# Sharing the convolution's Toeplitz ring loads between the SP and ACT DMA queues

A Trainium2 kernel in raw Bass, reviewed for correctness before it was run.

## The reference

~~~python
import numpy as np
import jax
import jax.numpy as jnp
def _softmax(x, axis=-1):
    return jax.nn.softmax(x, axis=axis)
def _gelu(x):
    return jax.nn.gelu(x, approximate=True)
def _silu(x):
    return jax.nn.silu(x)
def _sigmoid(x):
    return jax.nn.sigmoid(x)
def _layernorm(x, axis=-1, eps=1e-05):
    m = jnp.mean(x, axis=axis, keepdims=True)
    v = jnp.var(x, axis=axis, keepdims=True)
    return (x - m) / jnp.sqrt(v + eps)
def _scatter_add(tgt, idx, src, axis=0):
    return tgt.at[idx].add(src)
def _segment_sum(src, seg, n):
    return jax.ops.segment_sum(src, seg, n)
kernel_name = 'mk_hybrid_d1_jaxref_r4_97bbbd'
def setup_inputs(seed: int=0):
    np.random.seed(seed)
    _w = jnp.asarray
    def _L0_attn_a_setup():
        import jax, jax.numpy as jnp
        import numpy as np
        B, L, D = (2, 512, 256)
        H = 16
        HD = D // H
        WINDOW = 64
        def _window_mask(seq_len, window_size, dtype):
            half = window_size // 2
            i = jnp.arange(seq_len)[:, None]
            j = jnp.arange(seq_len)[None, :]
            allowed = jnp.abs(i - j) <= half
            return jnp.where(allowed, jnp.zeros((), dtype), jnp.asarray(-jnp.inf, dtype))
        key = jax.random.key(seed)
        k1, k2, k3 = jax.random.split(key, 3)
        s = 0.02
        return {'x': jax.random.normal(k1, (B, L, D), dtype=jnp.float32), 'w_qkv': jax.random.normal(k2, (D, 3 * D), dtype=jnp.float32) * s, 'b_qkv': jnp.zeros((3 * D,), dtype=jnp.float32), 'w_out': jax.random.normal(k3, (D, D), dtype=jnp.float32) * s, 'b_out': jnp.zeros((D,), dtype=jnp.float32)}
    _L0_attn_a_in = _L0_attn_a_setup()
    def _L0_attn_b_setup():
        import jax, jax.numpy as jnp
        import numpy as np
        B, L, H, N = (16, 256, 256, 64)
        def _s4_block(x, log_dt, A_real_log, A_imag, C_real, C_imag, D, W_out, b_out):
            Lq = x.shape[1]
            dt = jnp.exp(log_dt)
            A = -jnp.exp(A_real_log) + 1j * A_imag
            C = C_real + 1j * C_imag
            dtA = dt[:, None] * A
            coef = C * (jnp.exp(dtA) - 1.0) / A
            vand = jnp.exp(dtA[:, :, None] * jnp.arange(Lq, dtype=jnp.float32))
            kern = 2.0 * jnp.einsum('hn,hnl->hl', coef, vand).real
            n = 2 * Lq
            k_f = jnp.fft.rfft(kern, n=n)
            u_f = jnp.fft.rfft(x, n=n, axis=1)
            y = jnp.fft.irfft(u_f * k_f.T[None], n=n, axis=1)[:, :Lq, :]
            y = jax.nn.gelu(y + x * D)
            z = y @ W_out + b_out
            a, g = jnp.split(z, 2, axis=-1)
            return a * jax.nn.sigmoid(g)
        key = jax.random.key(seed)
        k = jax.random.split(key, 8)
        x = jax.random.normal(k[0], (B, L, H), dtype=jnp.float32)
        log_dt = np.log(0.001) + jax.random.uniform(k[1], (H,), dtype=jnp.float32) * (np.log(0.1) - np.log(0.001))
        A_real_log = jnp.log(0.5 * jnp.ones((H, N), dtype=jnp.float32))
        A_imag = jnp.pi * jnp.broadcast_to(jnp.arange(N, dtype=jnp.float32), (H, N))
        C_real = jax.random.normal(k[2], (H, N), dtype=jnp.float32) * 0.5 ** 0.5
        C_imag = jax.random.normal(k[3], (H, N), dtype=jnp.float32) * 0.5 ** 0.5
        D = jax.random.normal(k[4], (H,), dtype=jnp.float32)
        W_out = jax.random.normal(k[5], (H, 2 * H), dtype=jnp.float32) / np.sqrt(H)
        b_out = jnp.zeros((2 * H,), dtype=jnp.float32)
        return dict(x=x, log_dt=log_dt, A_real_log=A_real_log, A_imag=A_imag, C_real=C_real, C_imag=C_imag, D=D, W_out=W_out, b_out=b_out)
    _L0_attn_b_in = _L0_attn_b_setup()
    def _L0_ffn_setup():
        import jax, jax.numpy as jnp
        import numpy as np
        BLOCK = 16
        _GRID = jnp.array([0.0, 0.5, 1.0, 1.5, 2.0, 3.0, 4.0, 6.0], dtype=jnp.float32)
        _MID = jnp.array([0.25, 0.75, 1.25, 1.75, 2.5, 3.5, 5.0], dtype=jnp.float32)
        def fp4_quant_dequant(x):
            shape = x.shape
            xb = x.reshape(shape[:-1] + (shape[-1] // BLOCK, BLOCK))
            scale = jnp.max(jnp.abs(xb), axis=-1, keepdims=True) / 6.0
            scale = jnp.maximum(scale, jnp.float32(1e-12))
            xn = xb / scale
            idx = jnp.searchsorted(_MID, jnp.abs(xn))
            q = _GRID[idx] * jnp.sign(xn) * scale
            return q.reshape(shape)
        def fp4_linear(x, w):
            xq = fp4_quant_dequant(x)
            wq = fp4_quant_dequant(w)
            return jnp.einsum('bsk,nk->bsn', xq, wq)
        key = jax.random.key(seed)
        k1, k2, k3, k4 = jax.random.split(key, 4)
        H, I = (256, 704)
        x = jax.random.normal(k1, (4, 1024, H), dtype=jnp.float32)
        w_gate = jax.random.normal(k2, (I, H), dtype=jnp.float32) * 0.02
        w_up = jax.random.normal(k3, (I, H), dtype=jnp.float32) * 0.02
        w_down = jax.random.normal(k4, (H, I), dtype=jnp.float32) * 0.02
        return {'x': x, 'w_gate': w_gate, 'w_up': w_up, 'w_down': w_down}
    _L0_ffn_in = _L0_ffn_setup()
    _d = {'L0_attn_a_x': _L0_attn_a_in['x'], 'L0_attn_a_w_qkv': _L0_attn_a_in['w_qkv'], 'L0_attn_a_b_qkv': _L0_attn_a_in['b_qkv'], 'L0_attn_a_w_out': _L0_attn_a_in['w_out'], 'L0_attn_a_b_out': _L0_attn_a_in['b_out'], 'L0_attn_b_log_dt': _L0_attn_b_in['log_dt'], 'L0_attn_b_A_real_log': _L0_attn_b_in['A_real_log'], 'L0_attn_b_A_imag': _L0_attn_b_in['A_imag'], 'L0_attn_b_C_real': _L0_attn_b_in['C_real'], 'L0_attn_b_C_imag': _L0_attn_b_in['C_imag'], 'L0_attn_b_D': _L0_attn_b_in['D'], 'L0_attn_b_W_out': _L0_attn_b_in['W_out'], 'L0_attn_b_b_out': _L0_attn_b_in['b_out'], 'L0_ffn_w_gate': _L0_ffn_in['w_gate'], 'L0_ffn_w_up': _L0_ffn_in['w_up'], 'L0_ffn_w_down': _L0_ffn_in['w_down']}
    _x0 = _d['L0_attn_a_x']
    _d['L0_attn_a_x'] = jax.random.normal(jax.random.fold_in(jax.random.key(seed), 1), (4, 1024, 256), dtype=_x0.dtype)
    del _x0
    return _d
def reference(L0_attn_a_x, L0_attn_a_w_qkv, L0_attn_a_b_qkv, L0_attn_a_w_out, L0_attn_a_b_out, L0_attn_b_log_dt, L0_attn_b_A_real_log, L0_attn_b_A_imag, L0_attn_b_C_real, L0_attn_b_C_imag, L0_attn_b_D, L0_attn_b_W_out, L0_attn_b_b_out, L0_ffn_w_gate, L0_ffn_w_up, L0_ffn_w_down):
    def _L0_attn_a_ref(x, w_qkv, b_qkv, w_out, b_out):
        import jax, jax.numpy as jnp
        import numpy as np
        B, L, D = (2, 512, 256)
        H = 16
        HD = D // H
        WINDOW = 64
        def _window_mask(seq_len, window_size, dtype):
            half = window_size // 2
            i = jnp.arange(seq_len)[:, None]
            j = jnp.arange(seq_len)[None, :]
            allowed = jnp.abs(i - j) <= half
            return jnp.where(allowed, jnp.zeros((), dtype), jnp.asarray(-jnp.inf, dtype))
        b, l, d = x.shape
        qkv = x @ w_qkv + b_qkv
        qkv = qkv.reshape(b, l, 3, H, HD)
        q = jnp.transpose(qkv[:, :, 0], (0, 2, 1, 3))
        k = jnp.transpose(qkv[:, :, 1], (0, 2, 1, 3))
        v = jnp.transpose(qkv[:, :, 2], (0, 2, 1, 3))
        scale = 1.0 / np.sqrt(HD)
        scores = jnp.einsum('bhqd,bhkd->bhqk', q, k) * scale
        scores = scores + _window_mask(l, WINDOW, scores.dtype)[None, None]
        attn = jax.nn.softmax(scores, axis=-1)
        out = jnp.einsum('bhqk,bhkd->bhqd', attn, v)
        out = jnp.transpose(out, (0, 2, 1, 3)).reshape(b, l, d)
        return out @ w_out + b_out
    def _L0_attn_b_ref(x, log_dt, A_real_log, A_imag, C_real, C_imag, D, W_out, b_out):
        import jax, jax.numpy as jnp
        import numpy as np
        B, L, H, N = (16, 256, 256, 64)
        def _s4_block(x, log_dt, A_real_log, A_imag, C_real, C_imag, D, W_out, b_out):
            Lq = x.shape[1]
            dt = jnp.exp(log_dt)
            A = -jnp.exp(A_real_log) + 1j * A_imag
            C = C_real + 1j * C_imag
            dtA = dt[:, None] * A
            coef = C * (jnp.exp(dtA) - 1.0) / A
            vand = jnp.exp(dtA[:, :, None] * jnp.arange(Lq, dtype=jnp.float32))
            kern = 2.0 * jnp.einsum('hn,hnl->hl', coef, vand).real
            n = 2 * Lq
            k_f = jnp.fft.rfft(kern, n=n)
            u_f = jnp.fft.rfft(x, n=n, axis=1)
            y = jnp.fft.irfft(u_f * k_f.T[None], n=n, axis=1)[:, :Lq, :]
            y = jax.nn.gelu(y + x * D)
            z = y @ W_out + b_out
            a, g = jnp.split(z, 2, axis=-1)
            return a * jax.nn.sigmoid(g)
        return _s4_block(x, log_dt, A_real_log, A_imag, C_real, C_imag, D, W_out, b_out)
    def _L0_ffn_ref(x, w_gate, w_up, w_down):
        import jax, jax.numpy as jnp
        import numpy as np
        BLOCK = 16
        _GRID = jnp.array([0.0, 0.5, 1.0, 1.5, 2.0, 3.0, 4.0, 6.0], dtype=jnp.float32)
        _MID = jnp.array([0.25, 0.75, 1.25, 1.75, 2.5, 3.5, 5.0], dtype=jnp.float32)
        def fp4_quant_dequant(x):
            shape = x.shape
            xb = x.reshape(shape[:-1] + (shape[-1] // BLOCK, BLOCK))
            scale = jnp.max(jnp.abs(xb), axis=-1, keepdims=True) / 6.0
            scale = jnp.maximum(scale, jnp.float32(1e-12))
            xn = xb / scale
            idx = jnp.searchsorted(_MID, jnp.abs(xn))
            q = _GRID[idx] * jnp.sign(xn) * scale
            return q.reshape(shape)
        def fp4_linear(x, w):
            xq = fp4_quant_dequant(x)
            wq = fp4_quant_dequant(w)
            return jnp.einsum('bsk,nk->bsn', xq, wq)
        gate = fp4_linear(x, w_gate)
        y = fp4_linear(x, w_up)
        h = jax.nn.silu(gate) * y
        return fp4_linear(h, w_down)
    x = L0_attn_a_x
    x = x + _L0_attn_a_ref(_layernorm(x, axis=-1), L0_attn_a_w_qkv, L0_attn_a_b_qkv, L0_attn_a_w_out, L0_attn_a_b_out)
    x = x + _L0_ffn_ref(_layernorm(x, axis=-1), L0_ffn_w_gate, L0_ffn_w_up, L0_ffn_w_down)
    x = x + _L0_attn_b_ref(_layernorm(x, axis=-1), L0_attn_b_log_dt, L0_attn_b_A_real_log, L0_attn_b_A_imag, L0_attn_b_C_real, L0_attn_b_C_imag, L0_attn_b_D, L0_attn_b_W_out, L0_attn_b_b_out)
    x = x + _L0_ffn_ref(_layernorm(x, axis=-1), L0_ffn_w_gate, L0_ffn_w_up, L0_ffn_w_down)
    return x
_drawn_inputs = setup_inputs
def setup_inputs(seed=0):
    import zlib
    import numpy as np
    out = dict(_drawn_inputs(seed))
    spreads = {'L0_attn_a_b_qkv': (0.0, 0.1),
     'L0_attn_a_b_out': (0.0, 0.1),
     'L0_attn_b_A_real_log': (-0.6931471824645996, 0.2),
     'L0_attn_b_b_out': (0.0, 0.1)}
    factors = {'L0_attn_a_w_qkv': 3.796}
    for name, (base, spread) in spreads.items():
        noise = np.random.default_rng([zlib.crc32(name.encode()), seed]).standard_normal(out[name].shape)
        drawn = base * np.exp(spread * noise) if base else spread * noise
        out[name] = jnp.asarray(drawn.astype(out[name].dtype))
    for name, factor in factors.items():
        out[name] = (out[name] * factor).astype(out[name].dtype)
    return out
~~~

## The kernel before

This version passed the check below.

Parts that the change does not touch are left out, as marked.

~~~python
from contextlib import ExitStack
import numpy as np
import concourse.bass as bass
from concourse import mybir
F32 = mybir.dt.float32
BF16 = mybir.dt.bfloat16
I32 = mybir.dt.int32
ALU = mybir.AluOpType
ACT = mybir.ActivationFunctionType
AX = mybir.AxisListType
P = 128
BATCH, SEQ, D = 4, 1024, 256
DT = D // P
TPB = SEQ // P
NT = BATCH * TPB
HEADS, HD = 16, 16
HALF_WINDOW = 32
QW = 32
KW = QW + 2 * HALF_WINDOW
WPT = P // QW
QT = 64
KT = QT + 2 * HALF_WINDOW
TPT = P // QT
VC = HD + 1
FIRST_REGION = 48128
FF = 704
FFT = -(-FF // P)
BLOCK = 16
XB, HB = D // BLOCK, FF // BLOCK
WB = HB + XB
WN = FF + D
AHEAD = 4
DOWN = 4
LAY = 9
WSTEPS = NT + AHEAD
WIDE = 512
NARROW = FF - WIDE
WQUADS = 8
VALS, PARTS, TURNS = 4, 2, 3
MODES = 64
CH = 64
CPT = P // CH
SUB = CH // 2
NCHUNK = SEQ // CH
LA, LB = 32, 32
HC = 16
GN = HC * LB
GCH = D // HC
ROW = SEQ + P
TW = SEQ + CH
G, RING, INNER = 2, 8, 6
CPB = 8
EPS = 1e-5
NEG = -1e30
TWO22 = float(2 ** 22)
CLAMP = 1.5 * TWO22
TIE = 1.0 - 2.0 ** -22
MAGIC = 1.5 * 2 ** 23
TWO_PI = 6.283184
ONES = float(np.array([0x3F803F80], np.uint32).view(np.float32)[0])
B_QKV, B_OUT, B_S4 = 0, 3 * D, 4 * D
LEAD = 7
DENSE = 12
FILL = 3
UNITS = 4 * NT
OVER = 31
RODE = NT + 5 - OVER - AHEAD - 1
HALVES = NT // 4
LAST = NT - 6
class Signals(dict):
# ... lines 71 to 73 left out
    def __missing__(self, name):
        self[name] = self.ctx.enter_context(self.nc.semaphore(name))
# ... lines 76 to 82 left out
def hybrid_block_kernel(nc, a, out):
    pe, act, dve, pool, sp = nc.tensor, nc.scalar, nc.vector, nc.gpsimd, nc.sync
    with ExitStack() as ctx:
        s = Signals(nc, ctx)
        def sb(name, shape, dt, where=ctx):
            return where.enter_context(nc.sbuf_tensor(name, shape, dt))
        def dram(name, shape, dt):
            return nc.dram_tensor(name, shape, dt, kind="Internal").ap()
        banks = ctx.enter_context(nc.psum_tensor("banks", [P, 8, 512], F32))
# ... lines 92 to 112 left out
        f1_nbias = sb("f1_nbias", [P, NT], F32)
        kern_rev = dram("kern_rev", [2, D, ROW], BF16)
        qk_rows = dram("qk_rows", [2, 2, 2, HEADS, HD, SEQ // 2], BF16)
        v_rows = dram("v_rows", [BATCH, SEQ + 2 * HALF_WINDOW, HEADS * VC], F32)
# ... lines 117 to 155 left out
        with ExitStack() as own:
            y = sb("s4_y", [P, NT, D], F32, own)
            yT = [sb(f"s4_yT{i}", [P, 2, DT, P], BF16, own) for i in range(2)]
            sg = [sb(f"s4_sg{i}", [P, D], F32, own) for i in range(2)]
            T_outer = [sb(f"s4_t{i}", [P, G, ROW], BF16, own) for i in range(INNER, RING)]
        sb("first_region", [P, FIRST_REGION], mybir.dt.int8)
        PT = 3
        with ExitStack() as own:
# ... lines 164 to 166 left out
            Q = sb("q_stack", [P, HEADS // 2, SEQ], BF16, own)
            K = sb("k_stack", [P, 2, HEADS // 2, SEQ + 2 * HALF_WINDOW], BF16, own)
# ... lines 169 to 178 left out
        with ExitStack() as own:
            X = sb("s4_x", [P, D, CPT, TPB * BATCH, 2], BF16, own)
            T = [sb(f"s4_t{i}", [P, G, ROW], BF16, own) for i in range(INNER)] + T_outer
# ... lines 182 to 184 left out
        B_ST, B_AV, B_O, B_X, B_QK, B_G = 2, 3, 4, 5, 6, 7
        B_GATE, B_UP, B_GU, B_Z, B_Y, B_D, B_MAG = 0, 1, 2, 3, 4, 5, 6
        mag = banks[:, B_MAG:B_MAG + 2, :].rearrange("p b n -> p (b n)")
        def doubling(g):
            t = T[g % RING]
            if g % 2:
                return t[0:CH, :, SUB:SUB + TW], t[CH:P, :, 0:TW]
            return t[CH:P, :, 0:TW], t[0:CH, :, SUB:SUB + TW]
        def step_of(c):
            f, k = divmod(c, WSTEPS)
# ... lines 195 to 206 left out
        STEPS = range(-LEAD, NT + 5)
        LAG = 8
# ... lines 209 to 212 left out
        WJOBS = [(r, min(P, FF - r * P)) for r in range(FFT)] + [(r, P) for r in range(DT)]
        WQ_SCALE, WQ_ABS, WQ_ROUND, WQ_TURN, WQ_HIGH, WQ_LOW = 3, 4, 7, (9, 12), (10, 13), (11, 14)
# ... lines 215 to 237 left out
        def sp_program():
            for i in range(8):
                sp.dma_start(x[:, 4 * i:4 * i + 4, :], xin[:, 4 * i:4 * i + 4, :]).then_inc(s[f"x_in{i}"], 16)
                if i == 0:
# ... lines 242 to 246 left out
                    sp.wait_ge(s["b_split"], 1)
                    for src, o, n in ((0, B_QKV, 6), (6, B_OUT, 2), (8, B_S4, 4)):
                        for k in range(3):
                            sp.dma_start(b_rows[k, o:o + P * n].rearrange("(p c) -> p c", c=n), bpart[:, k, src:src + n]
                                         ).then_inc(s["b_out"], 16)
                    sp.dma_start(dvec[:], a["D"].rearrange("(o n) -> o n", o=1).to_broadcast([3, D])).then_inc(s["d_in"], 16)
# ... lines 253 to 265 left out
            for v in range(2):
                sp.dma_start(kern_rev[v, :, SEQ:ROW].rearrange("(p c) z -> p c z", p=P),
                             zb[:, 0:2 * P].rearrange("p (c z) -> p c z", c=2)).then_inc(s["kern_pad"], 16)
            sp.wait_ge(s["par_moved"], 1)
            for j, name in enumerate(("C_real", "C_imag")):
                for dup in range(2):
                    sp.dma_start(par[:, j, :, dup, :], a[name].rearrange("(t p) n -> p t n", p=P)
                                 ).then_inc(s["par_in"], 16)
            for i, src in ((3, a["w_out"]), (4, a["w_s4"][:, 0:D]), (5, a["w_s4"][:, D:2 * D])):
                sp.wait_ge(s["w_low"], i - 2)
                sp.dma_start(plain[i - 3][:], src.rearrange("(t p) n -> p t n", p=P)).then_inc(s[f"plain_in{i - 3}"], 16)
            for k in STEPS:
                for u in range(4):
                    sp_slot(k, u, 4 * (k + LEAD) + u)
        def sp_slot(k, u, slot):
            p = k + LEAD - 1
            if u == 0 and 0 <= p < NT:
# ... lines 283 to 287 left out
                if p % 4 == 3:
# ... lines 289 to 293 left out
                    for w in range(2):
                        for c in range(DT):
                            for v in range(2):
                                dst = qk_rows[half % 2, w, v, 8 * c:8 * c + 8].rearrange("h d t -> (h d) t")
                                sp.dma_start(dst, qk[:, w, c, v, :]).then_inc(s["qk_out"], 16)
            p = k + LEAD - 2
            if u == 0 and 0 <= p < NT and p % 4 == 3:
# ... lines 301 to 307 left out
                for w in range(2):
                    for even in range(2):
                        for r, v in enumerate(((0, 1, 0), (0, 0, 1))[w]):
                            src = qk_rows[h, w, v].rearrange("(s e) d t -> e d s t", e=2)[even]
                            p0, c0 = 64 * even + 16 * r, h * (SEQ // 2) + w * HALF_WINDOW
                            dst = Q[p0:p0 + 16] if w == 0 else K[p0:p0 + 16, (half // 2) % 2]
                            sp.dma_start(dst[:, :, c0:c0 + SEQ // 2], src).then_inc(s[f"stacked{h}"], 16)
            n = k - 1
            if u == 2 and 0 <= n < NT:
# ... lines 317 to 326 left out
            if u == 3 and 0 <= n < NT:
# ... lines 328 to 332 left out
                if n == 0:
                    sp.wait_ge(s["v_edge"], 16 * 8)
                src = v_rows[b]
                src = bass.AP(tensor=src.tensor, offset=src.offset + t * P * HEADS * VC,
                              ap=[[HEADS * VC, KT], [QT * HEADS * VC, TPT], [1, HEADS * VC]])
                sp.dma_start(vw[n % 2][:], src).then_inc(s[f"v_win{n % 2}"], 16)
            w, j = wq_at(slot + 5)
            if j == 0:
# ... lines 341 to 350 left out
            if j == 7:
                sp.wait_ge(s["kern_low"], c + 1)
                for v in range(2):
                    dst = kern_rev[v, c * HC:(c + 1) * HC, 0:SEQ].rearrange("h (a b) -> a h b", b=LB)
                    sp.dma_start(dst, kh[c % 2][:, v, :].rearrange("p (h b) -> p h b", b=LB)
                                 ).then_inc(s[f"kern_out{c % 2}"], 16)
        def wq_loaded(w):
            return 32 * (w + 1) if w < FFT else 32 * FFT + 16 * (w + 1 - FFT)
        def pool_program():
# ... lines 360 to 393 left out
            for k in range(RODE, NT + DOWN + 2):
                if k == RODE:
                    pool_f1_rstd(NT // TPB - 1, settle)
                pool_feed(0, k, step)
            pool.wait_ge(s["conv"], D // G)
            pool_clear(1)
            for k in range(-AHEAD - 2, NT + 3):
                pool_feed(1, k, step)
        def pool_setup(settle, signal):
# ... lines 403 to 412 left out
            for r in range(0, HEADS, 4):
                for p0 in (32, 96):
                    yield settle(pool.memset(words[p0:p0 + 32, r:r + 4, HALF_WINDOW // 2:(HALF_WINDOW + SEQ) // 2], ONES))
            for b in range(2):
                for e in (0, SEQ + HALF_WINDOW):
# ... lines 418 to 462 left out
                pool_rstd(n, 4 + n % 2, "sp_aggr", "sp_rstd", step)
        def pool_f1_rstd(g, settle):
            n = slice(g * TPB, (g + 1) * TPB)
            pool.wait_ge(s["f1_aggr"], (g + 1) * TPB)
            settle(pool.tensor_scalar(f1_rstd[:, n], f1_mv[:, n, 1], EPS, None, ALU.add))
            settle(pool.tensor_tensor(f1_rstd[:, n], f1_rstd[:, n], mhalf[:].to_broadcast([P, TPB]), ALU.pow))
            settle(pool.tensor_tensor(f1_nbias[:, n], f1_mv[:, n, 0], f1_rstd[:, n], ALU.mult))
            pool.tensor_scalar(f1_nbias[:, n], f1_nbias[:, n], -1.0, None, ALU.mult).then_inc(s["f1_rstd"], 1)
        def pool_low(c):
            f, k, cols = step_of(c)
            st = ffn[f]["st"][c % PARTS]
            pool.wait_ge(s["f_high"], c + 1)
            pool.tensor_tensor(st[:, 1, cols], ffn[f]["val"][c % VALS][:, cols], st[:, 0, cols], ALU.subtract
                               ).then_inc(s["f_low"], 1)
        def pool_rstd(n, slot, aggr, done, step):
            pool.wait_ge(s[aggr], n % NT + 1)
            if done == "f_rstd" and n >= NT + 2:
                pool.wait_ge(s["f_norm"], n - 1)
            if done == "sp_rstd" and n >= 2:
                pool.wait_ge(s["sp_norm"], n - 1)
            pool.tensor_scalar(rstd[:, slot, :], mv[:, slot, 1:2], EPS, None, ALU.add).then_inc(s["pool_step"], 1)
            pool.wait_ge(s["pool_step"], step.up())
            if done == "at_rstd":
                pool.tensor_tensor(rstd[:, slot, :], rstd[:, slot, :], mhalf[:], ALU.pow).then_inc(s[done], 1)
                return
            pool.tensor_tensor(rstd[:, slot, :], rstd[:, slot, :], mhalf[:], ALU.pow).then_inc(s["pool_step"], 1)
            pool.wait_ge(s["pool_step"], step.up())
            pool.tensor_scalar(nbias[:, slot, :], mv[:, slot, 0:1], rstd[:, slot, :], -1.0, ALU.mult, ALU.mult
                               ).then_inc(s[done], 1)
        def pool_wq(slot):
            w, j = wq_at(slot)
            if j == WQ_ROUND:
                r, rows = WJOBS[w]
                n = 2 * D if w < FFT else FF
                nb = n // BLOCK
                mag = wq_mag[0:rows, 0:n].rearrange("p (n k) -> p n k", k=BLOCK)
                pool.wait_ge(s["wq_quant"], w + 1)
                pool.tensor_tensor(mag, mag, wq_sc[0:rows, 0:nb].unsqueeze(2).to_broadcast([rows, nb, BLOCK]), ALU.mult
                                   ).then_inc(s["wq_unit"], 1)
        def pool_gen(slot):
            c, j = gen_at(slot)
            if c is None:
                return
            hs = slice(c * HC, (c + 1) * HC)
            v3 = lambda t: t[:].rearrange("p (h b) -> p h b", b=LB)
            by_h = lambda t: t[:, hs].unsqueeze(2).to_broadcast([P, HC, LB])
            by_b = cnt[:].unsqueeze(1).to_broadcast([P, HC, LB])
            if j == 0:
                if c == 0:
                    pool.wait_ge(s["gen_setup"], 1)
                else:
                    pool.wait_ge(s["kern_mm"], c)
                pool.tensor_tensor(v3(g_a), by_h(f), by_b, ALU.mult).then_inc(s["gen_a"], 1)
                pool.tensor_tensor(v3(g_P), by_h(f32), by_b, ALU.mult).then_inc(s["gen_p"], 1)
                pool.tensor_tensor(v3(g_mag), by_h(dre), by_b, ALU.mult)
                pool.tensor_tensor(v3(g_k), by_h(dre32), by_b, ALU.mult).then_inc(s["gen_mag"], 1)
            if j == 5:
                pool.wait_ge(s["d_split"], 1)
                pool.tensor_copy(drow[:, :, LB - 1:LB], dsel[:, hs].unsqueeze(2)).then_inc(s["gen_d"], 1)
        def pool_scale(c):
            f, k, cols = step_of(c)
            b, i = ffn[f], c % VALS
            blocks = slice(cols.start // BLOCK, cols.stop // BLOCK)
            nb = blocks.stop - blocks.start
            val = b["val"][i][:, cols].rearrange("p (n k) -> p n k", k=BLOCK)
            pool.wait_ge(s["f_recip"], c + 1)
            pool.tensor_tensor(val, val, b["sc"][i][:, 1, blocks].unsqueeze(2).to_broadcast([P, nb, BLOCK]), ALU.mult
                               ).then_inc(s["f_scaled"], 1)
        def pool_unit(c):
            f, k, cols = step_of(c)
            b, i = ffn[f], c % VALS
            blocks = slice(cols.start // BLOCK, cols.stop // BLOCK)
            nb = blocks.stop - blocks.start
            val = b["val"][i][:, cols].rearrange("p (n k) -> p n k", k=BLOCK)
            pool.wait_ge(s["f_quant"], c + 1)
            pool.tensor_tensor(val, val, b["sc"][i][:, 0, blocks].unsqueeze(2).to_broadcast([P, nb, BLOCK]), ALU.mult
                               ).then_inc(s["f_unit"], 1)
        def act_program():
            for k in STEPS:
                for u in range(4):
                    act_slot(k, u, 4 * (k + LEAD) + u)
                if k >= OVER:
                    act_feed(0, k - OVER - AHEAD - 1)
            for k in range(RODE, NT + LAY):
                act_feed(0, k)
            for b in range(D // CPB):
                for g in range(4 * b, 4 * b + 4):
                    act_double(g + 4)
                if b == 0:
                    continue
                act_gelu(b - 1)
            act_gelu(D // CPB - 1)
            for k in range(-AHEAD - 3, NT + 2):
                act_feed(1, k)
        def act_feed(f, k):
            c = f * WSTEPS + k + AHEAD
            if 0 <= k < NT:
                act_silu(f * NT + k)
            if f == 1 and 0 <= k + AHEAD + 3 < NT:
                act_y_high(k + AHEAD + 3)
            if -AHEAD <= k - 2 < NT:
                act_high(c - 2)
            if -AHEAD <= k - 1 < NT:
                act_abs(c - 1)
            if f == 1 and 0 <= k + AHEAD + 2 < NT:
                act_gate(k + AHEAD + 2)
            if 0 <= k + AHEAD + 1 < NT:
                act_norm(f * NT + k + AHEAD + 1)
            n = k - DOWN - 3
            if f == 0 and LAST <= n < NT and n % 2:
                act.wait_ge(s["sp_low"], n + 1)
                act.wait_ge(s["x_laid"], n // 2)
                spread_half(act, n, 1)
            if f == 0 and 0 <= k - DOWN - 2 < NT:
                act_spread(k - DOWN - 2)
            if f == 0 and 0 <= k + 1 - LAY < NT and (k + 1 - LAY) % 2:
                act_lay(k + 1 - LAY)
        def act_spread(n):
            act.wait_ge(s["sp_rstd"], n + 1)
            if n:
                act.wait_ge(s["sp_low"], n)
            xn = banks[:, B_Y, 0:D]
            act.activation(xn, x[:, n, :], ACT.Identity, bias=nbias[:, 4 + n % 2, :], scale=rstd[:, 4 + n % 2, :]
                           ).then_inc(s["sp_norm"], 1)
            act.wait_ge(s["sp_norm"], n + 1)
            if n >= 4 and n % 2 == 0:
                act.wait_ge(s["x_spread"], 128 * (n // 2 - 1))
            act.activation(sp_xh[n // 2 % 2][:, n % 2, :, 1], xn, ACT.Copy).then_inc(s["sp_high"], 1)
        def act_lay(n):
            b, i = divmod(n, TPB)
            act.wait_ge(s["x_spread"], 128 * (n // 2 + 1))
            if n == 1:
                act.wait_ge(s["a_res"], NT)
            words = X[:].rearrange("p d j n v -> p (d j n v)").bitcast(F32)
            words = words.rearrange("p (d j i b) -> p j d i b", d=D, j=CPT, b=BATCH)
            src = spread[:].rearrange("p j t d v -> p (j t d v)").bitcast(F32).rearrange("p (j t d) -> p j d t", j=CPT, t=2)
            for j in range(CPT):
                ins = act.activation(words[:, j, :, i - 1:i + 1, b], src[:, j], ACT.Copy)
            ins.then_inc(s["x_laid"], 1)
        def act_y_high(n):
            act.wait_ge(s["y_turned"], n + 1)
            if n >= 2:
                act.wait_ge(s["z"], n - 1)
            act.activation(yT[n % 2][:, 0], by_tile(banks[:, B_Y, 0:D]), ACT.Copy).then_inc(s["y_high"], 1)
        def act_gate(n):
            act.wait_ge(s["z"], n + 1)
            if n >= 2:
                act.wait_ge(s["gated"], n - 1)
            act.activation(sg[n % 2][:], z_bank(n)[:, D:2 * D], ACT.Tanh, scale=0.5).then_inc(s["sigmoid"], 1)
        def act_slot(k, u, slot):
            U = 4 * k + u
            p = k + LEAD
            if slot in W_SLOTS:
                i = W_SLOTS.index(slot)
                dst, c = WPIECES[i]
                act.wait_ge(s[f"plain_in{i % 3}"], 16 * (i // 3 + 1))
                act.activation(dst[:, 0, :, c:c + D], plain[i % 3][:], ACT.Copy).then_inc(s["w_high"], 1)
            if u == 3 and 0 <= k - 3 < NT:
                n = k - 3
                act.wait_ge(s["o_turned"], n + 1)
                if n >= 2:
                    act.wait_ge(s["out_proj"], n - 1)
                act.activation(oT[n % 2][:, 0], by_tile(banks[:, B_O, 0:D]), ACT.Copy).then_inc(s["o_high"], 1)
            if u == 0 and 0 <= p - 1 < NT:
                n = p - 1
                pos = (n % 4) * P
                act.wait_ge(s["v_proj"], n + 1)
                act.wait_ge(s["v_ones"], 1)
                if n >= 2:
                    act.wait_ge(s[f"v_row{n % 2}"], 16 * (n // 2))
                act.activation(vt[n % 2][:, :, 0:HD], banks[:, B_X, D:2 * D].rearrange("p (h d) -> p h d", h=HEADS),
                               ACT.Copy).then_inc(s["v_copied"], 1)
                act.wait_ge(s["qk_proj"], n + 1)
                if n >= 4:
                    act.wait_ge(s["qk_out"], 128 * (n // 4))
                act.activation(qk[:, :, :, 0, pos:pos + P], banks[:, B_QK, :].rearrange("p (w c t) -> p w c t", w=2, c=DT),
# ... lines 639 to 647 left out
            V = U - LAG
# ... lines 649 to 656 left out
        def act_wq(slot):
# ... lines 658 to 666 left out
            if half is not None:
                act.wait_ge(s["wq_turned"], wq_rounds(w) + half + 1)
                if w == FFT and half == 0:
                    act.wait_ge(s["wdn_zero"], 1)
                for dst, src in wq_copies(w, half, 0):
                    ins = act.activation(dst, src, ACT.Copy)
                ins.then_inc(s["wq_high"], 1)
        def act_gen(slot):
# ... lines 675 to 700 left out
        def act_norm(m):
# ... lines 702 to 714 left out
            if m == NT:
                act.wait_ge(s["conv"], D // G)
            act.activation(ffn[m // NT]["val"][c % VALS][:, 0:D], x[:, m % NT, :], ACT.Identity, bias=bias, scale=scale
                           ).then_inc(s["f_norm"], 1)
# ... lines 719 to 734 left out
        def act_double(g):
            if g < D // G and g % 8 == 7:
                act.wait_ge(s[f"ring{g % RING}"], 32 * (g // RING + 1))
                act.activation(*doubling(g), ACT.Copy).then_inc(s["doubled_act"], 1)
        def act_gelu(b):
            dst = y[:, :, b * CPB:(b + 1) * CPB].rearrange("p n c -> p c n")
            act.wait_ge(s["summed"], b + 1)
            act.activation(dst, dst, ACT.Gelu_apprx_tanh).then_inc(s["gelu"], 1)
        dve_step = Count()
        def dve_program():
# ... lines 745 to 824 left out
        def dve_slot(k, u, slot):
            U = 4 * k + u
            p = k + LEAD
            if slot - 1 in W_SLOTS:
                i = W_SLOTS.index(slot - 1)
                dst, c = WPIECES[i]
                dve.wait_ge(s["w_high"], i + 1)
                dve.tensor_tensor(dst[:, 1, :, c:c + D], plain[i % 3][:], dst[:, 0, :, c:c + D], ALU.subtract
                                  ).then_inc(s["w_low"], 1)
            if u == 1 and 0 <= k - 3 < NT:
# ... lines 835 to 911 left out
        def dve_wq(slot):
# ... lines 913 to 943 left out
            if half is not None:
                dve.wait_ge(s["wq_high"], wq_rounds(w) + half + 1)
                for (dst, src), (high, _) in zip(wq_copies(w, half, 1), wq_copies(w, half, 0)):
                    ins = dve.tensor_tensor(dst, src, high, ALU.subtract)
                ins.then_inc(s["wq_low"], 1)
        def dve_gen(slot):
# ... lines 950 to 954 left out
            by_h = lambda t: t[:, hs].unsqueeze(2).to_broadcast([P, HC, LB])
            def near_zero(dst, turns, phase, done):
                dve.tensor_scalar(dst, turns, phase, MAGIC, ALU.add, ALU.add).then_inc(s["dve_step"], 1)
                dve.wait_ge(s["dve_step"], dve_step.up())
                dve.scalar_tensor_tensor(out=dst, in0=dst, scalar=MAGIC, in1=turns, op0=ALU.subtract, op1=ALU.subtract
                                         ).then_inc(s[done], 1)
            if j == 1:
# ... lines 962 to 984 left out
        def dve_gen_setup():
            def settle(ins):
                ins.then_inc(s["dve_step"], 1)
                dve.wait_ge(s["dve_step"], dve_step.up())
            def exp(dst, src, n):
                k, r, q, i = (t[:, 0:n] for t in (g_k, g_cos, g_sin, g_a))
                i = i.bitcast(I32)
                yield settle(dve.tensor_scalar(r, src, -87.0, 88.0, ALU.max, ALU.min))
                yield settle(dve.tensor_scalar(k, r, float(1 / np.log(2)), MAGIC, ALU.mult, ALU.add))
                yield settle(dve.tensor_scalar(k, k, MAGIC, None, ALU.subtract))
# ... lines 995 to 998 left out
                for c in (720.0, 120.0, 24.0, 6.0, 2.0, 1.0):
                    yield settle(dve.scalar_tensor_tensor(out=q, in0=q, scalar=1 / c, in1=r, op0=ALU.add, op1=ALU.mult))
                yield settle(dve.scalar_tensor_tensor(out=dst, in0=q, scalar=1.0, in1=i.bitcast(F32), op0=ALU.add,
                                                      op1=ALU.mult))
            tt = lambda o, u, v, op: settle(dve.tensor_tensor(o, u, v, op))
# ... lines 1004 to 1038 left out
            yield settle(dve.tensor_scalar(dre32[:], dre[:], float(LB), None, ALU.mult))
            for dst, phase in ((er[:], ph[:, 0:1]), (ei[:], 0.0)):
                yield settle(dve.tensor_scalar(dst, f[:], phase, MAGIC, ALU.add, ALU.add))
                yield settle(dve.scalar_tensor_tensor(out=dst, in0=dst, scalar=MAGIC, in1=f[:], op0=ALU.subtract,
                                                      op1=ALU.subtract))
            yield dve.memset(t1, 0.0).then_inc(s["gen_turns"], 1)
# ... lines 1045 to 1125 left out
        def dve_double(g):
            if g < D // G and g % 8 != 7:
                dve.wait_ge(s[f"ring{g % RING}"], 32 * (g // RING + 1))
                dve.tensor_copy(*doubling(g)).then_inc(s["doubled"], 1)
        def dve_sum(b):
            src = banks[:, b % 4, :].rearrange("p (c n v) -> p c n v", c=CPB, v=2)
            dst = y[:, :, b * CPB:(b + 1) * CPB].rearrange("p n c -> p c n")
            dve.wait_ge(s["conv"], CPB // G * (b + 1))
            dve.tensor_reduce(dst, src, AX.X, ALU.add).then_inc(s["summed"], 1)
        def pe_program():
            for k in STEPS:
# ... lines 1137 to 1185 left out
        def pe_slot(k, u, slot):
            U = 4 * k + u
# ... lines 1188 to 1255 left out
        def pe_scores(U):
# ... lines 1257 to 1274 left out
            for hh in range(4):
                h2, p0 = 4 * kk + hh, 64 * even
                for g in range(WPT):
                    q0 = t * P + g * QW
                    ins = pe.matmul(banks[g * QW:(g + 1) * QW, U % 2, hh * KW:(hh + 1) * KW],
                                    Q[p0:p0 + 48, h2, q0:q0 + QW], K[p0:p0 + 48, b % 2, h2, q0:q0 + KW],
                                    start=False, stop=True, skip_group_check=True)
            ins.then_inc(s["scores"], 1)
        def pe_scores_T(V):
# ... lines 1284 to 1295 left out
            for hh in range(4):
                h2, p0 = 4 * kk + hh, 64 * even
                for g in range(TPT):
                    q0 = t * P + g * QT
                    ins = pe.matmul(banks[:, B_ST, hh * P + g * QT:hh * P + (g + 1) * QT],
                                    K[p0:p0 + 50, b % 2, h2, q0:q0 + KT], Q[p0:p0 + 50, h2, q0:q0 + QT],
                                    start=False, stop=True, skip_group_check=True)
            ins.then_inc(s["scoresT"], 1)
# ... lines 1304 to 1369 left out
                    ins = pe.matmul(bank[:, hh * LB:(hh + 1) * LB], g_P[:, hh * LB:(hh + 1) * LB],
                                    g_Q[:, hh * LB:(hh + 1) * LB], start=False, stop=True, skip_group_check=True)
                ins.then_inc(s["kern_mm"], 1)
        def pe_gate(m):
            pe_turned(x_step(m))
            if m == 0:
                pe.wait_ge(s["wq_low"], wq_rounds(len(WJOBS)))
            elif m == NT:
                pe.wait_ge(s["gate_res"], AHEAD + 2)
            if m:
                pe.wait_ge(s["f_silu"], m)
            pe_gate_up(m, 0, banks[:, B_GATE, :], 0).then_inc(s["f_gate_w"], 1)
            if m and m < NT:
                pe.wait_ge(s["f_silu_n"], m)
            elif m:
                pe.wait_ge(s["f_h"], m)
            pe_gate_up(m, 0, banks[:, B_GU, 0:NARROW], WIDE).then_inc(s["f_gate"], 1)
        def pe_turned(c):
            pe.wait_ge(s[f"f_wT{c % PARTS}"], 16 * (c // PARTS + 1))
        def pe_up(m):
            if m:
                pe.wait_ge(s["f_h"], m)
            pe_gate_up(m, 1, banks[:, B_UP, :], 0).then_inc(s["f_up_w"], 1)
            if m >= NT:
                pe.wait_ge(s["f_silu_n"], m + 1)
            elif m:
                pe.wait_ge(s["f_recip"], m + AHEAD)
            pe_gate_up(m, 1, up_narrow(m), WIDE).then_inc(s["f_up"], 1)
        def z_bank(n):
            return banks[:, B_GATE if n % 2 and n < AHEAD + 2 else B_Z, :]
        def up_narrow(m):
            return banks[:, B_Z, 0:NARROW] if m < NT else banks[:, B_GU, NARROW:2 * NARROW]
        def pe_gate_up(m, w, o, c0):
            xT = ffn[m // NT]["wT"][x_step(m) % TURNS]
            cols = slice(c0, c0 + o.shape[1])
            for c in range(DT):
                ins = matmul3(o, (xT[:, 0, c], xT[:, 1, c]), [wgu[:, v, c, w, cols] for v in range(2)],
                              c == 0, c == DT - 1)
            return ins
        def pe_down(m):
            c = x_step(m) + AHEAD
            hT = ffn[m // NT]["wT"][c % TURNS]
            pe_turned(c)
            if m:
                pe.wait_ge(s["f_res"], m)
            for q in range(FFT):
                n = min(P, FF - q * P)
                ins = matmul3(banks[:, B_D, 0:D], [hT[0:n, v, DT + q] for v in range(2)], [wdn[0:n, v, q] for v in range(2)],
                              q == 0, q == FFT - 1)
            ins.then_inc(s["f_down"], 1)
        def pe_conv(b):
            if b == 0:
                pe.wait_ge(s["x_laid"], NT // 2)
            if b >= 4:
                pe.wait_ge(s["summed"], b - 3)
            for h in range(b * CPB, (b + 1) * CPB):
                g = h // G
                if h % G == 0:
                    if g % 8 == 7:
                        pe.wait_ge(s["doubled_act"], g // 8 + 1)
                    else:
                        pe.wait_ge(s["doubled"], 7 * (g // 8) + g % 8 + 1)
                bank = banks[:, b % 4, (h % CPB) * 64:(h % CPB + 1) * 64]
                for w in [0, -1] + list(range(1, NCHUNK - 1)):
                    i0 = max(0, -(-w // 2))
                    u = SEQ - P - CH * w + SUB * (g % 2)
                    ins = pe.matmul(bank[:, 2 * BATCH * i0:2 * NT], T[g % RING][:, h % G, u:u + P],
                                    X[:, h, w % CPT, 0:NT - BATCH * i0, :].rearrange("p n v -> p (n v)"), start=(w == 0), stop=True,
                                    skip_group_check=True)
                if h % G == G - 1:
                    ins.then_inc(s["conv"], 1)
        WPIECES = [(wqkv, 0), (wqkv, D), (wqkv, 2 * D), (wout, 0), (ws4, 0), (ws4, D)]
        W_SLOTS = [0, 1, 2, 8, 10, 12]
        PAR_SLOTS = [1, 6]
        SETUP_PER_SLOT, SETUP_AT, POOL_PER_SLOT = 3, [8, 4, 4, 4], 4
        GEN_SINES = 13
        def sp_rest():
            for c in range(WSTEPS):
                sp_turn(c)
                n = c - AHEAD - DOWN
                if n >= 0:
                    sp_spread(n)
            for n in range(WSTEPS - AHEAD - DOWN, NT):
                sp_spread(n)
            sp.wait_ge(s["x_laid"], NT // 2)
            for g in range(INNER, D // G):
                if g >= RING:
                    sp.wait_ge(s["conv"], g - RING + 1)
                sp_load(g)
            for c in range(WSTEPS, 2 * WSTEPS):
                sp_turn(c)
                n = c - WSTEPS - AHEAD - DOWN
                if n >= 0:
                    sp_store(n)
            for n in range(WSTEPS - AHEAD - DOWN, NT):
                sp_store(n)
            sp.wait_ge(s["stored"], 16 * NT)
        def sp_store(n):
            sp.wait_ge(s["f_res"], NT + n + 1)
            sp.dma_start(xout[:, n, :], x[:, n, :]).then_inc(s["stored"], 16)
        def sp_turn(c):
            f, k, cols = step_of(c)
            b = ffn[f]
            m = f * NT + k - TURNS
            sp.wait_ge(s["f_low"], c + 1)
            if 0 <= k - TURNS < NT:
                sp.wait_ge(s["f_up"], m + 1)
            if k - TURNS >= AHEAD:
                sp.wait_ge(s["f_down"], m - AHEAD + 1)
            sp.dma_start_transpose(b["wT"][c % TURNS][:].rearrange("p v q t -> p (v q) t"),
                                   b["st"][c % PARTS][:].rearrange("p v n -> p (v n)")
                                   ).then_inc(s[f"f_wT{c % PARTS}"], 16)
        def sp_spread(n):
            if n % 2:
                if n == 1:
                    sp.wait_ge(s["a_res"], NT)
                sp.wait_ge(s["sp_low"], n + 1)
                if n >= 3:
                    sp.wait_ge(s["x_laid"], n // 2)
                spread_half(sp, n, 0)
                if n < LAST:
                    spread_half(sp, n, 1)
            if n == 0:
                for i in range(2):
                    sp.wait_ge(s[f"kern_out{i}"], 16 * GCH)
                sp.wait_ge(s["kern_pad"], 32)
            if n < INNER:
                sp_load(n)
        def spread_half(queue, n, v):
            for j in range(CPT):
                for q in range(CH // SUB):
                    r0 = j * CH + q * SUB
                    queue.dma_start(spread[q * CH + v * SUB:q * CH + (v + 1) * SUB, j, :, :, :],
                                    sp_xh[n // 2 % 2][r0:r0 + SUB, :, :, :]).then_inc(s["x_spread"], 16)
        def sp_load(g):
            n = (G - 1) * ROW + TW + SUB
            for v in range(2):
                src = bass.AP(tensor=kern_rev.tensor, offset=kern_rev.offset + (v * D + g * G) * ROW, ap=[[1, SUB], [1, n]])
                p0 = CH * (g % 2) + v * SUB
                dst = T[g % RING][p0:p0 + SUB].rearrange("p c u -> p (c u)")
                sp.dma_start(dst[:, 0:n], src).then_inc(s[f"ring{g % RING}"], 16)
        sp_program()
        sp_rest()
        pool_program()
        act_program()
        dve_program()
        pe_program()
_INS = {"x": "L0_attn_a_x", "w_qkv": "L0_attn_a_w_qkv", "b_qkv": "L0_attn_a_b_qkv", "w_out": "L0_attn_a_w_out",
        "b_out": "L0_attn_a_b_out", "log_dt": "L0_attn_b_log_dt", "A_real_log": "L0_attn_b_A_real_log",
        "A_imag": "L0_attn_b_A_imag", "C_real": "L0_attn_b_C_real", "C_imag": "L0_attn_b_C_imag",
        "D": "L0_attn_b_D", "w_s4": "L0_attn_b_W_out", "b_s4": "L0_attn_b_b_out", "w_gate": "L0_ffn_w_gate",
        "w_up": "L0_ffn_w_up", "w_down": "L0_ffn_w_down"}
def kernel(**inputs):
    import concourse.bacc as bacc
    from concourse.bass_utils import run_bass_kernel_spmd
    nc = bacc.Bacc("TRN2", target_bir_lowering=False, num_devices=1)
    arrays, aps = {}, {}
    for short, name in _INS.items():
        v = np.ascontiguousarray(inputs[name])
        arrays[f"in_{short}"] = v
        aps[short] = nc.dram_tensor(f"in_{short}", v.shape, mybir.dt.from_np(v.dtype), kind="ExternalInput").ap()
    out = nc.dram_tensor("out_x", (BATCH, SEQ, D), F32, kind="ExternalOutput").ap()
    hybrid_block_kernel(nc, aps, out)
    r = run_bass_kernel_spmd(nc, [arrays], core_ids=[0])
    return r.results[0]["out_x"]
~~~

## The change

The S4 convolution streams kernel rows from `kern_rev` through an eight-slot ring `T`, and until now SP issued both halves of every load. The change splits `sp_load` into `ring_load(queue, g, v)` and lets ACT issue the second half of every odd group from 7 on, so that SP issues three of the four DMAs per pair. ACT's loads sit between its doublings and gelus. Each one after the first waits on `conv` until the slot's previous group has been consumed.

~~~diff
--- before.py
+++ after.py
@@ -544,14 +544,18 @@
                 if k >= OVER:
                     act_feed(0, k - OVER - AHEAD - 1)
             for k in range(RODE, NT + LAY):
                 act_feed(0, k)
+            act.wait_ge(s["kern_pad"], 32)
+            ring_load(act, INNER + 1, 1)
             for b in range(D // CPB):
                 for g in range(4 * b, 4 * b + 4):
                     act_double(g + 4)
-                if b == 0:
-                    continue
-                act_gelu(b - 1)
+                    if g % 2 == 0 and RING + 1 + g < D // G:
+                        act.wait_ge(s["conv"], g + 2)
+                        ring_load(act, RING + 1 + g, 1)
+                if b:
+                    act_gelu(b - 1)
             act_gelu(D // CPB - 1)
             for k in range(-AHEAD - 3, NT + 2):
                 act_feed(1, k)
         def act_feed(f, k):
@@ -1451,12 +1455,14 @@
                     sp_spread(n)
             for n in range(WSTEPS - AHEAD - DOWN, NT):
                 sp_spread(n)
             sp.wait_ge(s["x_laid"], NT // 2)
-            for g in range(INNER, D // G):
-                if g >= RING:
-                    sp.wait_ge(s["conv"], g - RING + 1)
-                sp_load(g)
+            for g in range(INNER, D // G, 2):
+                for i in range(2):
+                    if g + i >= RING:
+                        sp.wait_ge(s["conv"], g + i - RING + 1)
+                    ring_load(sp, g + i, 0)
+                ring_load(sp, g, 1)
             for c in range(WSTEPS, 2 * WSTEPS):
                 sp_turn(c)
                 n = c - WSTEPS - AHEAD - DOWN
                 if n >= 0:
@@ -1493,22 +1499,22 @@
                 for i in range(2):
                     sp.wait_ge(s[f"kern_out{i}"], 16 * GCH)
                 sp.wait_ge(s["kern_pad"], 32)
             if n < INNER:
-                sp_load(n)
+                for v in range(2):
+                    ring_load(sp, n, v)
         def spread_half(queue, n, v):
             for j in range(CPT):
                 for q in range(CH // SUB):
                     r0 = j * CH + q * SUB
                     queue.dma_start(spread[q * CH + v * SUB:q * CH + (v + 1) * SUB, j, :, :, :],
                                     sp_xh[n // 2 % 2][r0:r0 + SUB, :, :, :]).then_inc(s["x_spread"], 16)
-        def sp_load(g):
+        def ring_load(queue, g, v):
             n = (G - 1) * ROW + TW + SUB
-            for v in range(2):
-                src = bass.AP(tensor=kern_rev.tensor, offset=kern_rev.offset + (v * D + g * G) * ROW, ap=[[1, SUB], [1, n]])
-                p0 = CH * (g % 2) + v * SUB
-                dst = T[g % RING][p0:p0 + SUB].rearrange("p c u -> p (c u)")
-                sp.dma_start(dst[:, 0:n], src).then_inc(s[f"ring{g % RING}"], 16)
+            src = bass.AP(tensor=kern_rev.tensor, offset=kern_rev.offset + (v * D + g * G) * ROW, ap=[[1, SUB], [1, n]])
+            p0 = CH * (g % 2) + v * SUB
+            dst = T[g % RING][p0:p0 + SUB].rearrange("p c u -> p (c u)")
+            queue.dma_start(dst[:, 0:n], src).then_inc(s[f"ring{g % RING}"], 16)
         sp_program()
         sp_rest()
         pool_program()
         act_program()
~~~

## The check

The check is the build for the chip, then a run in the instruction-level simulator with its race detector on. The run must end, and the outputs must be finite and agree with the reference within bounds. The ways it can end:

A. it passes
B. a data race: two accesses to the same memory (SBUF, PSUM or DRAM) that nothing orders, a PSUM bank conflict among them
C. a semaphore race: a wait that different increments can meet, or an increment or clear that is not ordered with a wait and can change what the wait sees
D. deadlock or hang: instructions wait on each other for ever, whether the build finds the cycle, the simulator stops, or the run times out
E. NaN or inf turns up in an output or on the way
F. wrong values: finite, but they differ from the reference by more than the check allows
G. a read of memory that was never written or still holds another tile's data, or an access out of bounds
H. the build refuses the kernel: no space, an operand or instruction that the hardware rules do not allow, or a check of the builder such as low-precision accumulation
I. the chip stops the program with an error

## The review, before the run

**Coverage of the loads.** `sp_spread` loads groups 0–5, both halves. SP's loop `range(INNER, D // G, 2)` runs g = 6, 8, …, 126 and issues (g,0), (g+1,0), (g,1). ACT issues (7,1) before its loop. It then issues `RING + 1 + g` for even g up to 118, which gives 9, 11, …, 127. Every half is loaded exactly once.

**Slot reuse.** Group g+9 takes the slot of group g+1. `act.wait_ge(s["conv"], g + 2)` says groups 0..g+1 are convolved. SP's `g + i - RING + 1` is the same bound, and (g,1) is issued after an even stronger one. `conv` also covers the doubling copy's read, since PE waits on `doubled` or `doubled_act` first. Safe.

**Ring semaphores.** Each use adds 16 + 16, for the odd groups from 7 on now from two queues, and the consumers wait for `32 * (g // RING + 1)`. That count needs both halves. Increments of the next round follow `conv`, which follows the consumer's wait, so they cannot meet an older wait. `x_spread` already took increments from both queues.

**Deadlock.**
- ACT's `act_double(g+4)` acts only when g+4 is 7 mod 8. Its ACT half was issued at iteration g−5, or before the loop for group 7.
- ACT's wait for `conv >= g+2` needs at most group g+1. If ACT doubles that group, it did so at iteration g−3.
- SP delays (g,1) until `conv >= g-6`, which needs group g−7. That group's ACT half was issued at iteration g−16.
- `act_gelu(b-1)` needs `summed >= b`. PE's `summed >= b-3` lags far behind.
- The DVE loop is not shown, but sums one block behind the doublings would still leave slack.

**Source rows in DRAM.** Directly before the load, ACT waits only for `kern_pad`, not `kern_out`. Its last `act_lay` has waited for `x_spread` 2048. SP issued its share of those DMAs after `sp_spread(0)` waited for both `kern_out` semaphores and the pad. The order is transitive. Later ACT loads inherit it through `conv` too. Group 7 reads 31 + 2272 = 2303 elements at most, inside its two rows of 1152.

**Least trusted place: the first ACT load, `ring_load(act, INNER + 1, 1)`.** T[7] belongs to `T_outer`, which shares the first region with earlier tenants. SP guards its own loads there with `sp.wait_ge(s["x_laid"], NT // 2)`; ACT has no such wait. Program order does not replace it. A DMA issued by ACT may start while the preceding activation still runs, and `act_feed` itself waits on `x_laid` before `spread_half(act, n, 1)`.

The wait for `x_spread` 2048 covers the ffn[0] buffers through `f_low`, `f_down`, `f_res` and `sp_low`, and it covers the DMAs that read `sp_xh`. The only access left uncovered is the last `act_lay`'s read of `spread`.

The allocation of `spread` is not shown. `y`, `yT` and `sg` take 36864 bytes, so T[7] occupies bytes 41472–46080 of the region; this load touches partitions 96–127. If `spread` lies there, this is a race.

One hint points elsewhere. SP waits for `a_res` NT immediately before first writing `spread`, as ACT does before first writing X. That suggests `spread` lives with X over the attention buffers. SP's `x_laid` wait would then protect `sp_xh`, which ACT's own wait already covers. The hint is not proof, because SP loads T[0] before that `a_res` wait.

**Other points.** Shapes, access patterns and arithmetic are those of the old `sp_load`. Plain DMAs issued from ACT already exist in the kernel. `ring_load` is defined before the programs are called. No new memory is read unwritten.

Chances: A 0.54, B 0.34, C 0.03, D 0.04, E 0.01, F 0.01, G 0.01, H 0.01, I 0.01.

Forecast: A

## The result

The version failed with a data race.

~~~text
RaceCondition: Single-core race (core 0)
WRITE(s4_t7) without proper synchronization with prior op READ(spread) which is Activation instruction #655, but this WRITE is only synchronized with Activation instructions through #650. The current op is SDMA packets on HWDGE queue of Activation (qActDynamicHW) engines 0,1,2,3,4,5,6,7,8,9,10,11,12,13,14,15 (#12 on engine 0).
Prior Instruction I-4736 : ACT Activation wait:S[x_spread]>=2048 out=[dt.float32@s4_x_set+27:[[16384, 128], [64, 256], [4, 2]]] in=[dt.float32@spread_set:[[1024, 128], [1, 256], [256, 2]], 0, 1, 0] func=ActivationFunctionType.Copy 
Current Instruction I-4739 : ACT DMACopy wait:S[kern_pad]>=32 out=[dt.bfloat16@s4_t7_set+221184:[[2304, 32], [1, 2272]]] in=[dt.bfloat16@kern_rev_set+311040:[[1, 32], [1, 2272]]] queue=qActDynamicHW mode=Copy oob_is_err=True cce_op=AluOpType.bypass single_packet=False ant_dge_precooked=True  update:S[ring7]+=16
~~~

## The repair

A later version passed the same check. Against the failing version:

~~~diff
--- before.py
+++ after.py
@@ -540,18 +540,19 @@
         def act_program():
             for k in STEPS:
                 for u in range(4):
                     act_slot(k, u, 4 * (k + LEAD) + u)
                 if k >= OVER:
                     act_feed(0, k - OVER - AHEAD - 1)
             for k in range(RODE, NT + LAY):
                 act_feed(0, k)
             act.wait_ge(s["kern_pad"], 32)
+            act.wait_ge(s["x_laid"], NT // 2)
             ring_load(act, INNER + 1, 1)
             for b in range(D // CPB):
                 for g in range(4 * b, 4 * b + 4):
                     act_double(g + 4)
                     if g % 2 == 0 and RING + 1 + g < D // G:
                         act.wait_ge(s["conv"], g + 2)
                         ring_load(act, RING + 1 + g, 1)
                 if b:
                     act_gelu(b - 1)
~~~

## Why

**Which instructions collide.** The current operation writes `s4_t7_set+221184` in rows of 2304 elements, and 221184 / 2304 = 96. That is `p0 = CH * (g % 2) + v * SUB` with g odd and v = 1. The source offset 311040 equals (256 + 14) · 1152, which is `(v * D + g * G) * ROW` for g = 7, v = 1. So this is `ring_load(act, INNER + 1, 1)`, ACT's load before its convolution loop.

The prior operation reads `spread` and waits for `S[x_spread]>=2048`. In `act_lay(n)` that wait is `128 * (n // 2 + 1)`, so n // 2 = 15 and n = 31. The output offset 27 = 6 · 4 + 3 agrees: j = 0, first row i − 1 = 6, batch b = 3. It is the first copy (j = 0) of the last `act_lay`.

**Why they share bytes.** T[7] is in `T_outer`, allocated in the first `own` block shown and fenced off by `sb("first_region", [P, FIRST_REGION], mybir.dt.int8)`. The declaration of `spread` is left out above. The report pairs a write of `s4_t7` with a read of `spread`, so the two tensors overlap.

**Why nothing orders them.** `act_lay(31)` runs in `act_feed(0, 39)`, and `act_feed(0, 40)` adds no further ACT work. Then come `act.wait_ge(s["kern_pad"], 32)` and the DMA.

`kern_pad` counts only the two pad stores into `kern_rev` and says nothing about ACT's progress. Being issued by ACT after the activation does not order the DMA's write after the activation's completion. The checker could prove order only through Activation instruction #650, while the read is #655.

The old SP code had the order. It waited for `x_laid` at `NT // 2` before its loop from `INNER`, where the loads into T[6] and T[7] began. The change moved the (7,1) load to ACT without that wait.

**The repair.** It adds `act.wait_ge(s["x_laid"], NT // 2)` before the load. `x_laid` rises by 1 per odd n, on the last copy of each `act_lay`, so 16 is reached only when `act_lay(31)` has finished its j = 1 copy. The load then follows every read of `spread` in the code shown.

This cures the fault and does not merely silence the check: it waits for exactly the event that frees the bytes. It cannot deadlock, because all sixteen increments come from earlier instructions of ACT's own program.

**What has nothing to do with it.** ACT's later loads follow `act.wait_ge(s["conv"], g + 2)`. `conv` rises only after `pe_conv(0)` has passed `pe.wait_ge(s["x_laid"], NT // 2)`. SP's loop keeps its own `x_laid` wait. The repair leaves both alone, and it leaves the `kern_pad` wait, the split into `ring_load` and the reshaped `if b:` as they were.

**Not settled.** The exact overlap of `spread` with T[7] is not shown, nor whether the failing order would have changed any output value.

## On a chip

The hazard is real on a chip, not only an objection of the checker: the Trainium skill's PSUM page says the sequencer waits for earlier engine instructions to be dispatched, not completed, so ACT could issue the DMA while its own copy of `spread` is still queued or running. Kernel rows landing first in partitions 96–127 could put wrong values into `X`, with nothing to signal it. No run shows how often the DMA would win; its start-up latency might hide the race.

## The review in hindsight

The review named the right line, the missing wait and the mechanism. It wrote that "ACT has no such wait" and that "Program order does not replace it". It then chose A at 0.54 over B at 0.34.

The step that went wrong is "That suggests `spread` lives with X over the attention buffers." It set an open hazard aside on a guess about a declaration that is left out above. The review itself admitted that "The hint is not proof".

The visible code pointed the other way. In the code shown, `x_laid` is raised only by `act_lay`, whose accesses are reading `spread` and writing X. SP waited for it directly before its loads from `INNER`, the first ones into `T_outer`, while T[0] to T[5] were loaded without that final wait. `T_outer` lies in the first region, which `first_region` reserves before X is allocated, so X is unlikely to share its bytes. That leaves `spread` as the natural thing the wait protected.

The alternative, that the wait was there for `sp_xh` alone, fits poorly: `x_spread` counts the DMAs that read `sp_xh` directly. The review's checks of coverage, counts and deadlock fit the repaired version's pass.

## What to carry to other kernels

When a DMA moves from one queue to another, list every wait that preceded it on the old queue, including those above the loop, and find for each an equal order on the new queue. Issue order alone does not order a DMA issued by a compute engine after the completion of that engine's earlier compute instructions; check that a semaphore wait or an explicit drain covers every earlier conflicting access by them to the bytes. Where memory is shared by tensors of different names, treat an unexplained wait before a buffer's first use as protection for an earlier tenant until code shows otherwise.
